# Transformer layer: LoRA attention with rotary embedding, then top-8 routed experts

A Trainium2 kernel in raw Bass, and a series of changes to it. Each change is traced through the code, then its result is given.

The kernel runs an attention block that writes its result to an internal DRAM tensor, then an experts block that reads it. In the experts block each batch of 512 tokens passes through 20 chunks of 128 hidden columns: 16 chunks of routed experts and 4 of shared ones. The tensor engine runs `up` a few chunks ahead of `down`, the scalar engine applies Silu, the vector engine weighs the result and rounds it to `gated_hi`, and GpSimd forms the remainder `gated_lo`. Normalisation, transposition and routing of the next batch are interleaved at fixed chunk steps of the present one. Each engine follows its own program, and counted semaphores order the ring slots, the PSUM tiles and the batches.

## The inputs

The reference program's inputs, by name, type and shape:

~~~text
L0_attn_x: float32 [16, 512, 128]
L0_attn_Wq: float32 [1024, 128]
L0_attn_Wk: float32 [256, 128]
L0_attn_Wv: float32 [256, 128]
L0_attn_Wo: float32 [128, 1024]
L0_attn_qA: float32 [8, 128]
L0_attn_qB: float32 [1024, 8]
L0_attn_kA: float32 [8, 128]
L0_attn_kB: float32 [256, 8]
L0_attn_vA: float32 [8, 128]
L0_attn_vB: float32 [256, 8]
L0_attn_oA: float32 [8, 1024]
L0_attn_oB: float32 [128, 8]
L0_ffn_router_w: float32 [128, 64]
L0_ffn_router_b: float32 [64]
L0_ffn_w1: float32 [64, 128, 32]
L0_ffn_b1: float32 [64, 32]
L0_ffn_w2: float32 [64, 32, 128]
L0_ffn_b2: float32 [64, 128]
L0_ffn_sw1: float32 [2, 128, 256]
L0_ffn_sb1: float32 [2, 256]
L0_ffn_sw2: float32 [2, 256, 128]
L0_ffn_sb2: float32 [2, 128]
~~~

## The kernel

This version passes the check below. Parts that the changes do not touch are left out, as marked.

~~~python
from contextlib import ExitStack
import concourse.bass as bass
from concourse import mybir
F32 = mybir.dt.float32
F32R = mybir.dt.float32r
ALU = mybir.AluOpType
ACT = mybir.ActivationFunctionType
AX_X = mybir.AxisListType.X
P = 128
NQ, NKV, HD, RANK = 16, 4, 64, 8
HALF = HD // 2
NE, EH, TOPK = 64, 32, 8
ES, HS = 2, 256
EPS = 1e-5
LORA_SCALE = 16 / RANK
QK_SCALE = HD ** -0.5
class Batch:
    def __init__(self, const, reg=None):
        self.const, self.reg = const, reg
        self.parity = const % 2
    def plus(self, n):
        return Batch(self.const + n, self.reg)
    def index(self):
        return self.const if self.reg is None else self.reg * 2 + self.const
    def nth(self, per_batch, k):
        base = self.const * per_batch + k
        return base if self.reg is None else self.reg * (2 * per_batch) + base
    def has(self, per_batch, k):
        return self.const * per_batch + k > 0
def attention_block(nc, ctx, args, x1_dram):
    x, Wq, Wk, Wv, Wo, qA, qB, kA, kB, vA, vB, oA, oB, cos_t, sin_t, ident_d, sel_d = args
    NB, S, D = x.shape
    TT = S // P
    UNITS = NQ * TT
    GROUPS = UNITS // 4
    PAIRS = NQ // 2
    QKV = (NQ + 2 * NKV) * HD
    OCH = QKV // P
    PROJ = TT * (QKV // 512)
    assert D == P and S == 512 and NB % 2 == 0 and NB >= 4
    def sb(name, shape, dt=F32):
        return ctx.enter_context(nc.sbuf_tensor(name, shape, dt))
    def psum(name):
        return ctx.enter_context(nc.psum_tensor(name, [P, 512], F32))
    def sem(name):
        return ctx.enter_context(nc.semaphore(name))
# ... lines 47 to 64 left out
    INV_ROWS = 32 + NQ
# ... lines 66 to 131 left out
    def unit(u):
        g = u // 4
        pair, half = g // 2, g % 2
        qt = 2 * half + u % 4 // 2
        return pair * 2 + u % 2, qt
    assert UNITS % 3 == 1
    def bank_of(u):
        return ps_prep if u == UNITS - 1 else ps_scores[u % 3]
    def before_in_bank(u):
        return u - 4 if u < 3 else u - 3
    def tile_and_columns(n):
        return n // 3, (2, 0, 1)[n % 3]
# ... lines 144 to 149 left out
    JOBS = len(jobs)
    job_of = {job: j for j, job in enumerate(jobs)}
    assert max(job_at) < UNITS - 4
    PREP_PE = 1 + JOBS
    ATTEND_AT = {1: (0,), 2: (1,), 3: (2, 3)}
    PREP_STATS, PREP_NORM, PREP_X = 1, 5, 7
    POST_INV, POST_SCALE = 2, 3
    POST_PROJ = POST_SCALE + PAIRS
    POST_Y = POST_PROJ + PAIRS
    POST_NORM = [POST_Y + 6 + 2 * t for t in range(TT)]
    POST_SUM = POST_NORM[-1] + 2
    PER_POST_PE = 1 + PAIRS + 1
    def lora_of(o):
        return 0 if o < 8 else 1 if o < 10 else 2
# ... lines 164 to 166 left out
    def slots(eng, slot):
        slot(Batch(0), first=True, left=NB - 1)
        slot(Batch(1), left=NB - 2)
        if NB > 4:
            with eng.Fori(0, NB // 2 - 2) as i:
                slot(Batch(2, i), left=2)
                slot(Batch(3, i), left=2)
        slot(Batch(NB - 2), left=1)
        slot(Batch(NB - 1), left=0)
    @block.sync
    def _(sp):
# ... lines 178 to 193 left out
        def load_x(c):
            sp.wait_ge(prep_dve, c.nth(1, 0))
            sp.dma_start(x_in[:], x_tiles[:, bass.ds(c.index() * TT, TT), :]).then_inc(x_loaded, 16)
        def store_x1(a):
            sp.wait_ge(x1_done, a.nth(1, 1))
            sp.dma_start(x1_tiles[:, bass.ds(a.index() * TT, TT), :], x1[:]).then_inc(x1_stored, 16)
        def load_x_again(a):
            if a.has(1, 0):
                sp.wait_ge(x1_done, a.nth(1, 0))
            sp.dma_start(x_again[:], x_tiles[:, bass.ds(a.index() * TT, TT), :]).then_inc(x_again_loaded, 16)
        def slot(b, left=0, first=False):
            if left >= 2:
                load_x(b.plus(2))
            if not first:
                load_x_again(b.plus(-1))
                store_x1(b.plus(-1))
# ... lines 210 to 214 left out
    @block.gpsimd
    def _(pool):
        nc.gpsimd.memset(minus_half[:], -0.5)
        nc.gpsimd.memset(eps[:], EPS).then_inc(ready_pool, 1)
        pool.wait_ge(ready_pool, 1)
        def rstd_of(which, b, stat, done, chain_value):
            pool.wait_ge(stat, b.nth(1, 1))
            nc.gpsimd.tensor_tensor(rstd[:, which, :], mean_var[:, which, :, 1], eps[:], ALU.add).then_inc(pool_chain, 1)
            pool.wait_ge(pool_chain, chain_value)
            nc.gpsimd.tensor_tensor(rstd[:, which, :], rstd[:, which, :], minus_half[:], ALU.pow).then_inc(done, 1)
        def rotate(c, n):
            heads = 8 if tile_and_columns(n)[1] < 2 else NKV
            c4 = rope_c[n % 2][:, 0:heads * HD].rearrange("p (h e i) -> p h e i", e=2, i=HALF)
            s4 = rope_s[n % 2][:, 0:heads * HD].rearrange("p (h e i) -> p h e i", e=2, i=HALF)
            pool.wait_ge(roped, c.nth(PROJ, n + 1))
            nc.gpsimd.tensor_tensor(c4[:, :, 0, :], c4[:, :, 0, :], s4[:, :, 1, :], ALU.subtract)
            nc.gpsimd.tensor_tensor(c4[:, :, 1, :], c4[:, :, 1, :], s4[:, :, 0, :], ALU.add).then_inc(rope_sum, 1)
        def slot(b, left=0, first=False):
            if left:
                rstd_of(0, b.plus(1), prep_stat, prep_rstd, 2 if first else b.nth(2, 1))
            for n in range(PROJ):
                if left:
                    rotate(b.plus(1), n)
                if n == 3 and not first:
                    rstd_of(1, b.plus(-1), post_stat, post_rstd, b.nth(2, 2 if left else 1))
# ... lines 240 to 244 left out
    @block.scalar
    def _(act):
        act.wait_ge(set_pe, 1)
        nc.scalar.activation(lora_b[:, 0:4, :], ps_scores[0][0:RANK, :], ACT.Copy, scale=LORA_SCALE)
        nc.scalar.activation(lora_b[:, 4:8, :], ps_scores[1][0:RANK, :], ACT.Copy, scale=LORA_SCALE)
        nc.scalar.activation(lora_b[:, 8:12, :], ps_scores[2][0:RANK, :], ACT.Copy, scale=LORA_SCALE)
        nc.scalar.activation(lora_b[:, 12, :], ps_turned[0][0:RANK, 0:P], ACT.Copy, scale=LORA_SCALE).then_inc(set_act, 1)
        act.wait_ge(set_pe, 2)
        for n in range(3):
            for c0, c1, is_v in ((0, 512, False),) if n < 2 else ((0, 256, False), (256, 512, True)):
# ... lines 255 to 259 left out
        ins.then_inc(set_act, 1)
        act.wait_ge(set_pe, 3)
        nc.scalar.activation(wo_t[:, 0:4, :], ps_turned[1][:].rearrange("p (c d) -> p c d", c=4), ACT.Copy)
        nc.scalar.activation(wo_t[:, 4:8, :], ps_out[:].rearrange("p (c d) -> p c d", c=4), ACT.Copy).then_inc(set_act, 1)
        def x_hi(c):
            act.wait_ge(prep_pe, c.nth(PREP_PE, 1))
            nc.scalar.activation(xt_hi[:], ps_prep[:], ACT.Copy).then_inc(xt_hi_done, 1)
        def stack_hi(c, j, n):
            tt, col = tile_and_columns(n)
            cols = slice(tt * P, tt * P + P)
            act.wait_ge(prep_pe, c.nth(PREP_PE, 1 + j + 1))
            for s in range(2):
                rows = slice(s * HD, s * HD + HD)
# ... lines 273 to 280 left out
        def exp(b, u):
            head, qt = unit(u)
            act.wait_ge(maxed, b.nth(UNITS, u + 1))
            if b.has(UNITS, u - 3):
                act.wait_ge(turned, b.nth(UNITS, u - 3))
            nc.scalar.activation(probs[:, u % 4, :], bank_of(u)[:], ACT.Exp,
                                 bias=neg_max[:, u % 4:u % 4 + 1],
                                 accum_out=sums[b.parity][:, qt, head:head + 1]).then_inc(exped, 1)
        def copy_turned(b, u):
            g = u // 4
            act.wait_ge(turned, b.nth(UNITS, u + 1))
            if u % 4 == 0 and b.has(GROUPS, g - 1):
                act.wait_ge(attended, b.nth(GROUPS, g - 1))
            qo = u % 4 // 2 * P
            nc.scalar.activation(probs_t[g % 2][:, u % 2, :, qo:qo + P],
                                 ps_turned[u % 2][:].rearrange("p (k q) -> p k q", k=4), ACT.Copy).then_inc(turned_out, 1)
        def copy_out(b, pair):
            act.wait_ge(attended, b.nth(GROUPS, 2 * pair + 2))
            if b.has(PAIRS, pair + 1 - PAIRS):
                act.wait_ge(projected, b.nth(PAIRS, pair + 1 - PAIRS))
            nc.scalar.activation(o_t[:, pair, :], ps_out[:], ACT.Copy).then_inc(o_copied, 1)
        def inverse_hi(a):
            act.wait_ge(post_pe, a.nth(PER_POST_PE, 1))
            nc.scalar.activation(inv_split[0:NQ, :], ps_post[0:NQ, :], ACT.Copy).then_inc(inv_hi_done, 1)
        def copy_y(a):
            act.wait_ge(projected, a.nth(PAIRS, PAIRS))
            nc.scalar.activation(y_t[:], ps_post[:], ACT.Copy).then_inc(y_copied, 1)
        def slot(b, left=0, first=False):
            for u in range(UNITS):
                if u % 8 == 4 and (u >= 12 or not first):
                    copy_out(b if u >= 12 else b.plus(-1), (u // 8 - 1) % PAIRS)
                if u + 2 < UNITS:
                    exp(b, u + 2)
                elif left:
                    exp(b.plus(1), u + 2 - UNITS)
                copy_turned(b, u)
                if not first and u == POST_INV:
                    inverse_hi(b.plus(-1))
                if not first and u == POST_Y:
                    copy_y(b.plus(-1))
                if left and u == PREP_X:
                    x_hi(b.plus(1))
                if left and u in job_at:
                    j, job = job_at[u]
                    if job[0] == "turn":
                        stack_hi(b.plus(1), j, job[1])
# ... lines 327 to 336 left out
    def _(dve):
# ... lines 338 to 345 left out
        def variance(which, src, stat):
            for t in range(TT):
                nc.vector.bn_stats(stats[:, which, t, :], src[:, t, :])
            dve.drain()
            for t in range(TT):
                last = nc.vector.bn_aggr(mean_var[:, which, t, :], stats[:, which, t, :])
            last.then_inc(stat, 1)
        def normalise(which, out, src, t):
            return nc.vector.tensor_scalar(out[:, t, :], src[:, t, :], mean_var[:, which, t, 0:1], rstd[:, which, t:t + 1],
                                           ALU.subtract, ALU.mult)
        def norm_x(c):
            dve.wait_ge(x_loaded, c.nth(16, 16))
            variance(0, x_in, prep_stat)
# ... lines 359 to 365 left out
        def x_lo(c):
            dve.wait_ge(xt_hi_done, c.nth(1, 1))
            nc.vector.tensor_tensor(xt_lo[:], ps_prep[:], xt_hi[:].bitcast(F32), ALU.subtract).then_inc(prep_free, 1)
        def rope_products(c, j, n):
# ... lines 370 to 380 left out
            nc.vector.tensor_tensor(rope_s[r][:, 0:width].rearrange("p (h i) -> p h i", i=HALF), src, sn,
                                    ALU.mult).then_inc(roped, 1)
        def stack_lo(c, n):
            tt, col = tile_and_columns(n)
# ... lines 385 to 398 left out
        def do_job(c, j, job):
            if job[0] == "proj":
                rope_products(c, j, job[1])
            else:
                stack_lo(c, job[1])
        def maxima(b, u):
            dve.wait_ge(scored, b.nth(UNITS, u + 1))
            if b.has(UNITS, u - 3):
                dve.wait_ge(exped, b.nth(UNITS, u - 3))
            nc.vector.reduce_max(neg_max[:, u % 4:u % 4 + 1], bank_of(u)[:], AX_X, negate=True).then_inc(maxed, 1)
        def inverse(a):
            dve.wait_ge(exped, a.nth(UNITS, UNITS))
            if a.has(PER_POST_PE, 1 - PER_POST_PE):
                dve.wait_ge(post_pe, a.nth(PER_POST_PE, 1 - PER_POST_PE))
            nc.vector.reciprocal(inv_sum[:], sums[a.parity][:]).then_inc(inv_done, 1)
        def inverse_lo(a):
            dve.wait_ge(inv_hi_done, a.nth(1, 1))
            nc.vector.tensor_tensor(inv_split[32:32 + NQ, :], ps_post[0:NQ, :], inv_split[0:NQ, :].bitcast(F32), ALU.subtract).then_inc(inv_lo_done, 1)
        def scale_out(a, pair):
            dve.wait_ge(post_pe, a.nth(PER_POST_PE, 2 + pair))
            dve.wait_ge(o_copied, a.nth(PAIRS, pair + 1))
            nc.vector.tensor_tensor(o_t[:, pair, :], o_t[:, pair, :], ps_post[:], ALU.mult).then_inc(scaled, 1)
        def y_stats(a):
            dve.wait_ge(post_pe, a.nth(PER_POST_PE, PER_POST_PE))
            variance(1, ps_post[:].rearrange("p (t d) -> p t d", t=TT), post_stat)
        def y_norm(a, t):
            if t == 0:
                dve.wait_ge(post_rstd, a.nth(1, 1))
                if a.has(16, 0):
                    dve.wait_ge(x1_stored, a.nth(16, 0))
            normalise(1, x1, ps_post[:].rearrange("p (t d) -> p t d", t=TT), t).then_inc(post_dve, 1)
        def residual(a):
            dve.wait_ge(post_dve, a.nth(TT, TT))
            dve.wait_ge(x_again_loaded, a.nth(16, 16))
            nc.vector.tensor_tensor(x1[:], x1[:], x_again[:], ALU.add).then_inc(x1_done, 1)
        def slot(b, left=0, first=False):
            for u in range(UNITS):
                if u + 3 < UNITS:
                    maxima(b, u + 3)
                elif left:
                    maxima(b.plus(1), u + 3 - UNITS)
                if left and u == PREP_STATS:
                    norm_x(b.plus(1))
                if left and u == PREP_NORM:
                    norm_x_out(b.plus(1))
                if left and u == PREP_X:
                    x_lo(b.plus(1))
                if left and u in job_at:
                    do_job(b.plus(1), *job_at[u])
                if not first:
                    a = b.plus(-1)
                    if u == 0:
                        inverse(a)
                    if u == POST_INV:
                        inverse_lo(a)
                    if POST_SCALE <= u < POST_SCALE + PAIRS:
                        scale_out(a, u - POST_SCALE)
                    if u == POST_Y + 2:
                        y_stats(a)
                    if u in POST_NORM:
                        y_norm(a, POST_NORM.index(u))
                    if u == POST_SUM:
                        residual(a)
# ... lines 462 to 480 left out
    def _(pe):
# ... lines 482 to 516 left out
        def do_job(c, j, job):
# ... lines 518 to 520 left out
            if job[0] == "proj":
                rows, cols = slice(tt * P, tt * P + P), slice(col * 512, col * 512 + 512)
                mm(ps_prep[:], xt_hi[:, rows], wqkv_hi[:, cols], start=True, stop=False)
                mm(ps_prep[:], xt_hi[:, rows], wqkv_lo[:, cols], start=False, stop=False)
                mm(ps_prep[:], xt_lo[:, rows], wqkv_hi[:, cols], start=False, stop=True).then_inc(prep_pe, 1)
            else:
                pe.wait_ge(rope_sum, c.nth(PROJ, n + 1))
# ... lines 528 to 530 left out
        def scores(b, u, left=1):
# ... lines 532 to 542 left out
            mm(out[:], q, k_stack[b.parity][:, head // 4, 0, :], start=True, stop=False)
            mm(out[:], q, k_stack[b.parity][:, head // 4, 1, :], start=False, stop=True).then_inc(scored, 1)
        def turn_probs(b, u):
            pe.wait_ge(exped, b.nth(UNITS, u + 1))
# ... lines 547 to 571 left out
        def spread_inverse(a, pair):
            if pair == 0:
                pe.wait_ge(inv_lo_done, a.nth(1, 1))
            else:
                pe.wait_ge(scaled, a.nth(PAIRS, pair))
            mm(ps_post[:], sel[:, pair * P:(pair + 1) * P], inv_split[:], start=True, stop=True).then_inc(post_pe, 1)
        def project(a, pair):
            pe.wait_ge(scaled, a.nth(PAIRS, PAIRS))
            mm(ps_post[:], wo_t[:, pair, :], o_t[:, pair, :], start=(pair == 0), stop=(pair == PAIRS - 1)).then_inc(projected, 1)
        def turn_y(a):
            pe.wait_ge(y_copied, a.nth(1, 1))
            for t in range(TT):
                last = turn(ps_post[:, t * P:(t + 1) * P], y_t[:, t * P:(t + 1) * P], ident[:])
            last.then_inc(post_pe, 1)
        def slot(b, left=0, first=False):
            for u in range(UNITS):
                turn_probs(b, u)
                if u + 3 < UNITS:
                    scores(b, u + 3, left)
                elif left:
                    scores(b.plus(1), u + 3 - UNITS)
                if u >= 4 or not first:
                    for k in ATTEND_AT.get(u % 4, ()):
                        attend(b if u >= 4 else b.plus(-1), (u // 4 - 1) % GROUPS, k)
                if left and u == PREP_X - 1:
                    turn_x(b.plus(1))
                if left and u in job_at:
                    do_job(b.plus(1), *job_at[u])
                if not first:
                    a = b.plus(-1)
                    if u == POST_INV - 1:
                        inverse_rows(a)
                    if POST_SCALE <= u < POST_SCALE + PAIRS:
                        spread_inverse(a, u - POST_SCALE)
                    if POST_PROJ <= u < POST_PROJ + PAIRS:
                        project(a, u - POST_PROJ)
                    if u == POST_Y + 1:
                        turn_y(a)
# ... lines 610 to 621 left out
            spread_inverse(a, pair)
        for pair in range(PAIRS):
            project(a, pair)
        turn_y(a)
def experts_block(nc, ctx, args, x1_dram, out):
    router_w, router_b, w1, b1, w2, b2, sw1, sb1, sw2, sb2, ident_d = args
    NB, S, D = x1_dram.shape
    TT = S // P
    EC = NE * EH // P
    EPC = P // EH
    SC = ES * HS // P
    CHUNKS = EC + SC
    assert D == P and CHUNKS % 4 == 0
    def sb(name, shape, dt=F32):
        return ctx.enter_context(nc.sbuf_tensor(name, shape, dt))
    def psum(name):
        return ctx.enter_context(nc.psum_tensor(name, [P, 512], F32))
    def sem(name):
        return ctx.enter_context(nc.semaphore(name))
    w1_sb = sb("w1_sb", [P, CHUNKS * P])
    w1_hi = sb("w1_hi", [P, CHUNKS * P], F32R)
    w1_lo = sb("w1_lo", [P, CHUNKS * P], F32R)
    w2_sb = sb("w2_sb", [P, CHUNKS, D])
    w2_hi = sb("w2_hi", [P, CHUNKS, D], F32R)
    w2_lo = sb("w2_lo", [P, CHUNKS, D], F32R)
# ... lines 647 to 651 left out
    b2_lo = sb("b2_lo", [P, D], F32R)
    router_sb = sb("router_sb", [P, NE])
    router_bias = sb("router_bias", [P, NE])
    spread_raw = sb("spread_raw", [P, EC * P])
    spread = sb("spread", [P, EC * P], F32R)
    ident2 = sb("ident2", [P, P])
    xe_in = sb("xe_in", [P, TT, D])
    xe_norm = sb("xe_norm", [P, TT, D])
    xe_t = sb("xe_t", [P, S])
    xe_hi = [sb(f"xe_hi{i}", [P, S], F32R) for i in range(2)]
    xe_lo = [sb(f"xe_lo{i}", [P, S], F32R) for i in range(2)]
    weight_t = [sb(f"weight_t{i}", [P, S], F32R) for i in range(2)]
    hidden = sb("hidden", [P, 4, S])
    gated = sb("gated", [P, 4, S])
    gated_hi = sb("gated_hi", [P, 4, S], F32R)
    gated_lo = sb("gated_lo", [P, 4, S], F32R)
    logits = sb("logits", [P, TT, NE])
    expo = sb("expo", [P, TT, NE])
    chosen = sb("chosen", [P, TT, NE])
    weights = sb("weights", [P, TT, NE])
    weight_split = sb("weight_split", [P, TT, 2, NE])
    top8 = sb("top8", [P, TT, TOPK])
    small = sb("small", [P, 5, TT])
    ye_t = sb("ye_t", [P, S])
    xe_again = sb("xe_again", [P, TT, D])
    out_sb = sb("out_sb", [P, TT, D])
    stats = sb("stats2", [P, 2, TT, 6])
    mean_var = sb("mean_var2", [P, 2, TT, 2])
# ... lines 680 to 706 left out
    weighted = sem("weighted")
    gated_hi_done = sem("gated_hi_done")
    gated_lo_done = sem("gated_lo_done")
    down_done = sem("down_done")
    ye_copied = sem("ye_copied")
    post_pe2 = sem("post_pe2")
    post_stat2 = sem("post_stat2")
    post_rstd2 = sem("post_rstd2")
    post_dve2 = sem("post_dve2")
    xe_again_loaded = sem("xe_again_loaded")
    out_done = sem("out_done")
    out_stored = sem("out_stored")
    N_STATS, N_OUT, N_TURN, N_SPLIT, R_LOGITS, R_SHIFT, R_EXP = 0, 2, 3, 4, 4, 5, 6
    R_PROBS, R_TOP, R_MATCH, R_PICK, R_WEIGH, R_LO, R_TURN, R_COPY = 8, 9, 10, 11, 12, 13, 14, 14
    Y_TURN, Y_STATS, Y_NORM, Y_SUM = 1, 3, 16, 18
    LEAD = 3
    PREP_PE = 3
    ROUTE = 11
    x1_tiles = x1_dram.rearrange("b (t p) d -> p (b t) d", p=P)
    out_tiles = out.rearrange("b (t p) d -> p (b t) d", p=P)
    block = ctx.enter_context(nc.Block())
    def slots(eng, slot):
        slot(Batch(0), first=True, left=NB - 1)
        slot(Batch(1), left=NB - 2)
        if NB > 4:
            with eng.Fori(0, NB // 2 - 2) as i:
                slot(Batch(2, i), left=2)
                slot(Batch(3, i), left=2)
        slot(Batch(NB - 2), left=1)
        slot(Batch(NB - 1), left=0)
    @block.sync
    def _(sp):
# ... lines 739 to 741 left out
        sp.dma_start(router_bias[:], router_b.partition_broadcast(P)).then_inc(loaded_small, 16)
        sp.dma_start(bias_rows[0:EC, :], b1.rearrange("(c e) h -> c (e h)", e=EPC)).then_inc(loaded_small, 16)
        sp.dma_start(bias_rows[EC:CHUNKS, :], sb1.rearrange("e (c h) -> (e c) h", h=P)).then_inc(loaded_small, 16)
        sp.dma_start(bias_rows[CHUNKS:CHUNKS + ES, :], sb2).then_inc(loaded_small, 16)
        sp.dma_start(b2_sb[0:NE, :], b2).then_inc(loaded_small, 16)
        sp.dma_start(b2_sb[NE:2 * NE, :], b2).then_inc(loaded_small, 16)
        sp.dma_start(w1_sb[:, 0:EC * P].rearrange("d (e h) -> d e h", e=NE), w1.rearrange("e d h -> d e h")).then_inc(loaded_w1, 16)
        sp.dma_start(w1_sb[:, EC * P:CHUNKS * P].rearrange("d (e h) -> d e h", e=ES), sw1.rearrange("e d h -> d e h")).then_inc(loaded_w1, 16)
        sp.dma_start(w2_sb[:, 0:EC, :], w2.rearrange("(c e) h d -> (e h) c d", e=EPC)).then_inc(loaded_w2, 16)
        sp.dma_start(w2_sb[:, EC:CHUNKS, :], sw2.rearrange("e (c h) d -> h (e c) d", h=P)).then_inc(loaded_w2, 16)
        def load_x1(c):
            sp.wait_ge(norm_dve, c.nth(1, 0))
            sp.dma_start(xe_in[:], x1_tiles[:, bass.ds(c.index() * TT, TT), :]).then_inc(xe_loaded, 16)
        def load_again(a):
            if a.has(1, 0):
                sp.wait_ge(out_done, a.nth(1, 0))
            sp.dma_start(xe_again[:], x1_tiles[:, bass.ds(a.index() * TT, TT), :]).then_inc(xe_again_loaded, 16)
        def store(a):
            sp.wait_ge(out_done, a.nth(1, 1))
            sp.dma_start(out_tiles[:, bass.ds(a.index() * TT, TT), :], out_sb[:]).then_inc(out_stored, 16)
        def slot(b, left=0, first=False):
            if left >= 2:
                load_x1(b.plus(2))
            if not first:
                load_again(b.plus(-1))
                store(b.plus(-1))
# ... lines 768 to 773 left out
    def _(pool):
        nc.gpsimd.memset(minus_half[:], -0.5)
        nc.gpsimd.memset(eps[:], EPS)
        nc.gpsimd.memset(spread_raw[:], 0.0).then_inc(set_pool, 1)
        pool.wait_ge(set_pool, 1)
        view = spread_raw[:].rearrange("p (c e h) -> p c e h", c=EC, e=EPC)
        for half in range(2):
            nc.gpsimd.affine_select(out=view, in_=view, compare_op=ALU.not_equal, fill=1.0, base=-half * NE,
                                    pattern=[[-EPC, EC], [-1, EPC], [0, EH]], channel_multiplier=1).then_inc(set_pool, 1)
            pool.wait_ge(set_pool, 2 + half)
        def rstd_of(which, b, stat, done, chain_value):
            pool.wait_ge(stat, b.nth(1, 1))
            nc.gpsimd.tensor_tensor(rstd[:, which, :], mean_var[:, which, :, 1], eps[:], ALU.add).then_inc(pool_chain2, 1)
            pool.wait_ge(pool_chain2, chain_value)
            nc.gpsimd.tensor_tensor(rstd[:, which, :], rstd[:, which, :], minus_half[:], ALU.pow).then_inc(done, 1)
        def gate_lo(b, c):
            pool.wait_ge(gated_hi_done, b.nth(CHUNKS, c + 1))
            if b.has(CHUNKS, c - 3):
                pool.wait_ge(down_done, b.nth(CHUNKS, c - 3))
            nc.gpsimd.tensor_tensor(gated_lo[:, c % 4, :], gated[:, c % 4, :], gated_hi[:, c % 4, :].bitcast(F32),
                                    ALU.subtract).then_inc(gated_lo_done, 1)
        def slot(b, left=0, first=False):
            for c in range(CHUNKS):
                if c + LEAD < CHUNKS:
                    gate_lo(b, c + LEAD)
                elif left:
                    gate_lo(b.plus(1), c + LEAD - CHUNKS)
                if left and c == N_STATS:
                    rstd_of(0, b.plus(1), norm_stat, norm_rstd, 2 if first else b.nth(2, 1))
                if not first and c == Y_STATS:
                    rstd_of(1, b.plus(-1), post_stat2, post_rstd2, b.nth(2, 2 if left else 1))
        rstd_of(0, Batch(0), norm_stat, norm_rstd, 1)
# ... lines 806 to 810 left out
    def _(act):
        act.wait_ge(set_pe2, 1)
        nc.scalar.activation(bias_cols[:], ps_y[0][:, 0:CHUNKS + ES], ACT.Copy).then_inc(set_act2, 1)
        act.wait_ge(set_act2, 1)
        act.wait_ge(set_dve2, 1)
        def copy_x(c):
            act.wait_ge(prep_pe2, c.nth(PREP_PE, 1))
            if c.has(2, 0):
                act.wait_ge(split_dve, c.nth(2, 0))
            nc.scalar.activation(xe_t[:], ps_prep[:], ACT.Copy).then_inc(xe_copied, 1)
        def activate(b, c):
            act.wait_ge(up_done, b.nth(CHUNKS, c + 1))
            if c < EC:
                if b.has(EC, max(c - 3, 0)):
                    act.wait_ge(weighted, b.nth(EC, max(c - 3, 0)))
                dst = hidden
            else:
                act.wait_ge(gated_lo_done, b.nth(CHUNKS, c - 3))
                dst = gated
            nc.scalar.activation(dst[:, c % 4, :], ps_hidden[c % 2][:], ACT.Silu, bias=bias_cols[:, c:c + 1]).then_inc(activated, 1)
        def exponentials(c):
            act.wait_ge(route_dve, c.nth(ROUTE, 3))
            nc.scalar.activation(expo[:], logits[:], ACT.Exp).then_inc(route_exp, 1)
        def copy_y(b):
            act.wait_ge(down_done, b.nth(CHUNKS, CHUNKS))
            if b.has(1, 0):
                act.wait_ge(post_pe2, b.nth(1, 0))
            nc.scalar.activation(ye_t[:], ps_y[b.parity][:], ACT.Identity, bias=sb2_sum[:, 0:1]).then_inc(ye_copied, 1)
        def slot(b, left=0, first=False):
            for c in range(CHUNKS):
                if not first and c == 0:
                    copy_y(b.plus(-1))
                if c + LEAD < CHUNKS:
                    activate(b, c + LEAD)
                elif left:
                    activate(b.plus(1), c + LEAD - CHUNKS)
                if left and c == N_TURN:
                    copy_x(b.plus(1))
                if left and c == R_EXP:
                    exponentials(b.plus(1))
        copy_x(Batch(0))
        exponentials(Batch(0))
        for c in range(LEAD):
            activate(Batch(0), c)
        slots(act, slot)
        copy_y(Batch(NB - 1))
    @block.vector
    def _(dve):
        def variance(which, src, stat):
            for t in range(TT):
                nc.vector.bn_stats(stats[:, which, t, :], src[:, t, :])
            dve.drain()
            for t in range(TT):
                last = nc.vector.bn_aggr(mean_var[:, which, t, :], stats[:, which, t, :])
            last.then_inc(stat, 1)
        def normalise(which, out, src, t):
            return nc.vector.tensor_scalar(out[:, t, :], src[:, t, :], mean_var[:, which, t, 0:1], rstd[:, which, t:t + 1],
                                           ALU.subtract, ALU.mult)
        def norm_x(c):
            dve.wait_ge(xe_loaded, c.nth(16, 16))
            variance(0, xe_in, norm_stat)
        def norm_out(c):
            dve.wait_ge(norm_rstd, c.nth(1, 1))
            if c.has(PREP_PE, 1 - PREP_PE):
# ... lines 875 to 877 left out
            last.then_inc(norm_dve, 1)
        def split_x(c):
            dve.wait_ge(xe_copied, c.nth(1, 1))
            if c.has(CHUNKS, -CHUNKS):
# ... lines 882 to 885 left out
        def per_token(k):
            return small[:, k, :].unsqueeze(2).to_broadcast([P, TT, NE])
        def shift_logits(c):
            dve.wait_ge(prep_pe2, c.nth(PREP_PE, 2))
            bias = router_bias[:].unsqueeze(1).to_broadcast([P, TT, NE])
            nc.vector.tensor_tensor(logits[:], ps_prep[:, 0:TT * NE].rearrange("p (t e) -> p t e", t=TT), bias, ALU.add).then_inc(route_dve, 1)
            dve.wait_ge(route_dve, c.nth(ROUTE, 1))
            nc.vector.reduce_max(small[:, 0, :], logits[:], AX_X, negate=True).then_inc(route_dve, 1)
            dve.wait_ge(route_dve, c.nth(ROUTE, 2))
            nc.vector.tensor_tensor(logits[:], logits[:], per_token(0), ALU.add).then_inc(route_dve, 1)
        def probabilities(c):
            dve.wait_ge(route_exp, c.nth(1, 1))
            nc.vector.reduce_sum(small[:, 1, :], expo[:], AX_X).then_inc(route_dve, 1)
            dve.wait_ge(route_dve, c.nth(ROUTE, 4))
            nc.vector.reciprocal(small[:, 2, :], small[:, 1, :]).then_inc(route_dve, 1)
            dve.wait_ge(route_dve, c.nth(ROUTE, 5))
            nc.vector.tensor_tensor(expo[:], expo[:], per_token(2), ALU.mult).then_inc(route_dve, 1)
        def top(c):
            dve.drain()
            for t in range(TT):
                last = nc.vector.max(top8[:, t, :], expo[:, t, :])
            last.then_inc(route_dve, 1)
        def match(c):
            dve.wait_ge(route_dve, c.nth(ROUTE, 7))
            nc.vector.reduce_sum(small[:, 3, :], top8[:], AX_X)
            for t in range(TT):
                last = nc.vector.match_replace(chosen[:, t, :], top8[:, t, :], expo[:, t, :], -1.0)
            last.then_inc(route_dve, 1)
        def pick(c):
            dve.wait_ge(route_dve, c.nth(ROUTE, 8))
            nc.vector.scalar_tensor_tensor(weights[:], chosen[:], 0.0, expo[:], ALU.is_lt, ALU.mult)
            nc.vector.reciprocal(small[:, 4, :], small[:, 3, :]).then_inc(route_dve, 1)
        def weigh(c):
            dve.wait_ge(route_dve, c.nth(ROUTE, 9))
            nc.vector.tensor_tensor(weights[:], weights[:], per_token(4), ALU.mult).then_inc(route_dve, 1)
            dve.wait_ge(route_dve, c.nth(ROUTE, 10))
            if c.has(PREP_PE, 0):
                dve.wait_ge(prep_pe2, c.nth(PREP_PE, 0))
            nc.vector.tensor_copy(weight_split[:, :, 0, :].bitcast(F32R), weights[:]).then_inc(weight_ready, 1)
        def weigh_lo(c):
            dve.wait_ge(weight_ready, c.nth(2, 1))
            nc.vector.tensor_tensor(weight_split[:, :, 1, :], weights[:], weight_split[:, :, 0, :], ALU.subtract).then_inc(weight_ready, 1)
        def copy_weights(c):
            dve.wait_ge(prep_pe2, c.nth(PREP_PE, 3))
            if c.has(CHUNKS, -CHUNKS):
                dve.wait_ge(down_done, c.nth(CHUNKS, -CHUNKS))
            nc.vector.tensor_copy(weight_t[c.parity][:], ps_prep[:]).then_inc(route_dve, 1)
        def weigh_hidden(b, c):
            dve.wait_ge(activated, b.nth(CHUNKS, c + 1))
            if b.has(CHUNKS, c - 3):
                dve.wait_ge(gated_lo_done, b.nth(CHUNKS, c - 3))
            nc.vector.tensor_tensor(gated[:, c % 4, :], hidden[:, c % 4, :], ps_weight[c % 3][:], ALU.mult).then_inc(weighted, 1)
        def gate(b, c):
            if c < EC:
                weigh_hidden(b, c)
                dve.wait_ge(weighted, b.nth(EC, c + 1))
            else:
                dve.wait_ge(activated, b.nth(CHUNKS, c + 1))
            if b.has(CHUNKS, c - 3):
                dve.wait_ge(down_done, b.nth(CHUNKS, c - 3))
            nc.vector.tensor_copy(gated_hi[:, c % 4, :], gated[:, c % 4, :]).then_inc(gated_hi_done, 1)
        def y_stats(a):
            dve.wait_ge(post_pe2, a.nth(1, 1))
            variance(1, ps_y[a.parity][:].rearrange("p (t d) -> p t d", t=TT), post_stat2)
        def y_norm(a):
            dve.wait_ge(post_rstd2, a.nth(1, 1))
            if a.has(16, 0):
                dve.wait_ge(out_stored, a.nth(16, 0))
            for t in range(TT):
                last = normalise(1, out_sb, ps_y[a.parity][:].rearrange("p (t d) -> p t d", t=TT), t)
            last.then_inc(post_dve2, 1)
        def y_sum(a):
            dve.wait_ge(post_dve2, a.nth(1, 1))
            dve.wait_ge(xe_again_loaded, a.nth(16, 16))
            nc.vector.tensor_tensor(out_sb[:], out_sb[:], xe_again[:], ALU.add).then_inc(out_done, 1)
        ROUTER = {N_STATS: norm_x, N_OUT: norm_out, N_SPLIT: split_x, R_SHIFT: shift_logits, R_PROBS: probabilities,
                  R_TOP: top, R_MATCH: match, R_PICK: pick, R_WEIGH: weigh, R_LO: weigh_lo, R_COPY: copy_weights}
        def slot(b, left=0, first=False):
            for c in range(CHUNKS):
                if c + LEAD < CHUNKS:
                    gate(b, c + LEAD)
                elif left:
                    gate(b.plus(1), c + LEAD - CHUNKS)
                if left and c in ROUTER:
                    ROUTER[c](b.plus(1))
                if not first and c == Y_STATS:
                    y_stats(b.plus(-1))
                if not first and c == Y_NORM:
                    y_norm(b.plus(-1))
                if not first and c == Y_SUM:
                    y_sum(b.plus(-1))
        c = Batch(0)
        dve.wait_ge(loaded_small, 8 * 16)
        norm_x(c)
        norm_out(c)
        dve.wait_ge(set_act2, 1)
        nc.vector.tensor_tensor(sb2_sum[:], bias_cols[:, CHUNKS:CHUNKS + 1], bias_cols[:, CHUNKS + 1:CHUNKS + 2], ALU.add).then_inc(set_dve2, 1)
        nc.vector.tensor_copy(b2_hi[:], b2_sb[:]).then_inc(set_dve2, 1)
        dve.wait_ge(set_dve2, 2)
# ... lines 985 to 993 left out
        dve.wait_ge(loaded_w1, 32)
        nc.vector.tensor_copy(w1_hi[:], w1_sb[:]).then_inc(set_dve2, 1)
        dve.wait_ge(set_dve2, 4)
        nc.vector.tensor_tensor(w1_lo[:], w1_sb[:], w1_hi[:].bitcast(F32), ALU.subtract).then_inc(set_dve2, 1)
        dve.wait_ge(set_pool, 3)
        nc.vector.tensor_copy(spread[:], spread_raw[:]).then_inc(set_dve2, 1)
        dve.wait_ge(loaded_w2, 32)
        nc.vector.tensor_copy(w2_hi[:], w2_sb[:]).then_inc(set_dve2, 1)
        dve.wait_ge(set_dve2, 7)
        nc.vector.tensor_tensor(w2_lo[:], w2_sb[:], w2_hi[:].bitcast(F32), ALU.subtract).then_inc(set_dve2, 1)
        copy_weights(c)
        for k in range(LEAD):
            gate(c, k)
        slots(dve, slot)
        y_stats(Batch(NB - 1))
        y_norm(Batch(NB - 1))
        y_sum(Batch(NB - 1))
    @block.tensor
    def _(pe):
        mm, turn = nc.tensor.matmul, nc.tensor.transpose
        def turn_x(c):
            pe.wait_ge(norm_dve, c.nth(1, 1))
            if c.has(ROUTE, 0):
                pe.wait_ge(route_dve, c.nth(ROUTE, 0))
            for t in range(TT):
                last = turn(ps_prep[:, t * P:(t + 1) * P], xe_norm[:, t, :], ident2[:])
            last.then_inc(prep_pe2, 1)
        def make_logits(c):
            pe.wait_ge(xe_copied, c.nth(1, 1))
            for t in range(TT):
                last = mm(ps_prep[:, t * NE:(t + 1) * NE], xe_t[:, t * P:(t + 1) * P], router_sb[:], start=True, stop=True)
            last.then_inc(prep_pe2, 1)
        def turn_weights(c):
            pe.wait_ge(weight_ready, c.nth(2, 2))
            for t in range(TT):
                last = turn(ps_prep[:, t * P:(t + 1) * P], weight_split[:, t, :, :].rearrange("p a e -> p (a e)"), ident2[:])
            last.then_inc(prep_pe2, 1)
        def up(b, c):
# ... lines 1032 to 1034 left out
            if b.has(CHUNKS, c - 1):
                pe.wait_ge(activated, b.nth(CHUNKS, c - 1))
            if c < EC:
                if b.has(EC, max(c - 2, 0)):
                    pe.wait_ge(weighted, b.nth(EC, max(c - 2, 0)))
                mm(ps_weight[c % 3][:], spread[:, c * P:(c + 1) * P], weight_t[b.parity][:], start=True, stop=True)
            cols = slice(c * P, (c + 1) * P)
            out = ps_hidden[c % 2][:]
            mm(out, w1_hi[:, cols], xe_hi[b.parity][:], start=True, stop=False)
            mm(out, w1_hi[:, cols], xe_lo[b.parity][:], start=False, stop=False)
            mm(out, w1_lo[:, cols], xe_hi[b.parity][:], start=False, stop=True).then_inc(up_done, 1)
        def down(b, c):
            out = ps_y[b.parity][:]
            if c == 0:
                if b.has(1, -1):
                    pe.wait_ge(post_dve2, b.nth(1, -1))
                mm(out, b2_hi[:], weight_t[b.parity][:], start=True, stop=False)
                mm(out, b2_lo[:], weight_t[b.parity][:], start=False, stop=False)
            pe.wait_ge(gated_hi_done, b.nth(CHUNKS, c + 1))
            mm(out, w2_hi[:, c, :], gated_hi[:, c % 4, :], start=False, stop=False)
            mm(out, w2_lo[:, c, :], gated_hi[:, c % 4, :], start=False, stop=False)
            pe.wait_ge(gated_lo_done, b.nth(CHUNKS, c + 1))
            mm(out, w2_hi[:, c, :], gated_lo[:, c % 4, :], start=False, stop=(c == CHUNKS - 1)).then_inc(down_done, 1)
        def turn_y(a):
            pe.wait_ge(ye_copied, a.nth(1, 1))
            for t in range(TT):
                last = turn(ps_y[a.parity][:, t * P:(t + 1) * P], ye_t[:, t * P:(t + 1) * P], ident2[:])
            last.then_inc(post_pe2, 1)
        def slot(b, left=0, first=False):
            for c in range(CHUNKS):
                down(b, c)
                if c + LEAD < CHUNKS:
                    up(b, c + LEAD)
                elif left:
                    up(b.plus(1), c + LEAD - CHUNKS)
                if left and c == N_TURN:
                    turn_x(b.plus(1))
                if left and c == R_LOGITS:
                    make_logits(b.plus(1))
                if left and c == R_TURN:
                    turn_weights(b.plus(1))
                if not first and c == Y_TURN:
                    turn_y(b.plus(-1))
# ... lines 1078 to 1090 left out
def layer_kernel(nc, x, Wq, Wk, Wv, Wo, qA, qB, kA, kB, vA, vB, oA, oB, router_w, router_b,
                 w1, b1, w2, b2, sw1, sb1, sw2, sb2, cos_t, sin_t, ident_d, sel_d, out):
    x1_dram = nc.dram_tensor("x_after_attention", x.shape, F32, kind="Internal").ap()
    with ExitStack() as ctx:
        attention_block(nc, ctx, (x, Wq, Wk, Wv, Wo, qA, qB, kA, kB, vA, vB, oA, oB, cos_t, sin_t, ident_d, sel_d), x1_dram)
    with ExitStack() as ctx:
        experts_block(nc, ctx, (router_w, router_b, w1, b1, w2, b2, sw1, sb1, sw2, sb2, ident_d), x1_dram, out)
_INS = ['L0_attn_x', 'L0_attn_Wq', 'L0_attn_Wk', 'L0_attn_Wv', 'L0_attn_Wo', 'L0_attn_qA', 'L0_attn_qB', 'L0_attn_kA',
# ... lines 1099 to 1104 left out
    def tiled(a):
        return np.ascontiguousarray(a.astype(np.float32).reshape(seq // P, P, HALF).transpose(1, 0, 2))
# ... lines 1107 to 1110 left out
def kernel(**inputs):
# ... lines 1112 to 1119 left out
    args = [nc.dram_tensor(name, a.shape, _mybir.dt.from_np(a.dtype), kind="ExternalInput").ap()
            for name, a in arrays.items()]
    args.append(nc.dram_tensor("out_0_dram", shape, _mybir.dt.float32, kind="ExternalOutput").ap())
# ... lines 1123 to 1126 left out
~~~

## The check

Each version is built for the chip and then run in the instruction-level simulator with its race detector on. The run must end, and the outputs must be finite and agree with the reference within bounds. A version can fail by a data race (a PSUM bank conflict among them), a semaphore race, a deadlock, NaN or inf, wrong values, a read of memory that it has not written, or a refusal by the build. The simulator fills memory that was never written with NaN and refuses most reads of bytes that still belong to an earlier tile.

## Change 1, to the kernel above

~~~diff
--- before.py
+++ after.py
@@ -631,7 +631,9 @@
     EPC = P // EH
     SC = ES * HS // P
     CHUNKS = EC + SC
-    assert D == P and CHUNKS % 4 == 0
+    LEAD = 4
+    RING = LEAD + 1
+    assert D == P and CHUNKS % RING == 0
     def sb(name, shape, dt=F32):
         return ctx.enter_context(nc.sbuf_tensor(name, shape, dt))
     def psum(name):
@@ -661,10 +663,10 @@
     xe_hi = [sb(f"xe_hi{i}", [P, S], F32R) for i in range(2)]
     xe_lo = [sb(f"xe_lo{i}", [P, S], F32R) for i in range(2)]
     weight_t = [sb(f"weight_t{i}", [P, S], F32R) for i in range(2)]
-    hidden = sb("hidden", [P, 4, S])
-    gated = sb("gated", [P, 4, S])
-    gated_hi = sb("gated_hi", [P, 4, S], F32R)
-    gated_lo = sb("gated_lo", [P, 4, S], F32R)
+    hidden = sb("hidden", [P, RING, S])
+    gated = sb("gated", [P, RING, S])
+    gated_hi = sb("gated_hi", [P, RING, S], F32R)
+    gated_lo = sb("gated_lo", [P, RING, S], F32R)
     logits = sb("logits", [P, TT, NE])
     expo = sb("expo", [P, TT, NE])
     chosen = sb("chosen", [P, TT, NE])
@@ -788,9 +790,9 @@
             nc.gpsimd.tensor_tensor(rstd[:, which, :], rstd[:, which, :], minus_half[:], ALU.pow).then_inc(done, 1)
         def gate_lo(b, c):
             pool.wait_ge(gated_hi_done, b.nth(CHUNKS, c + 1))
-            if b.has(CHUNKS, c - 3):
-                pool.wait_ge(down_done, b.nth(CHUNKS, c - 3))
-            nc.gpsimd.tensor_tensor(gated_lo[:, c % 4, :], gated[:, c % 4, :], gated_hi[:, c % 4, :].bitcast(F32),
+            if b.has(CHUNKS, c + 1 - RING):
+                pool.wait_ge(down_done, b.nth(CHUNKS, c + 1 - RING))
+            nc.gpsimd.tensor_tensor(gated_lo[:, c % RING, :], gated[:, c % RING, :], gated_hi[:, c % RING, :].bitcast(F32),
                                     ALU.subtract).then_inc(gated_lo_done, 1)
         def slot(b, left=0, first=False):
             for c in range(CHUNKS):
@@ -821,13 +823,13 @@
         def activate(b, c):
             act.wait_ge(up_done, b.nth(CHUNKS, c + 1))
             if c < EC:
-                if b.has(EC, max(c - 3, 0)):
-                    act.wait_ge(weighted, b.nth(EC, max(c - 3, 0)))
+                if b.has(EC, max(c + 1 - RING, 0)):
+                    act.wait_ge(weighted, b.nth(EC, max(c + 1 - RING, 0)))
                 dst = hidden
             else:
-                act.wait_ge(gated_lo_done, b.nth(CHUNKS, c - 3))
+                act.wait_ge(gated_lo_done, b.nth(CHUNKS, c + 1 - RING))
                 dst = gated
-            nc.scalar.activation(dst[:, c % 4, :], ps_hidden[c % 2][:], ACT.Silu, bias=bias_cols[:, c:c + 1]).then_inc(activated, 1)
+            nc.scalar.activation(dst[:, c % RING, :], ps_hidden[c % 2][:], ACT.Silu, bias=bias_cols[:, c:c + 1]).then_inc(activated, 1)
         def exponentials(c):
             act.wait_ge(route_dve, c.nth(ROUTE, 3))
             nc.scalar.activation(expo[:], logits[:], ACT.Exp).then_inc(route_exp, 1)
@@ -932,18 +934,18 @@
             nc.vector.tensor_copy(weight_t[c.parity][:], ps_prep[:]).then_inc(route_dve, 1)
         def weigh_hidden(b, c):
             dve.wait_ge(activated, b.nth(CHUNKS, c + 1))
-            if b.has(CHUNKS, c - 3):
-                dve.wait_ge(gated_lo_done, b.nth(CHUNKS, c - 3))
-            nc.vector.tensor_tensor(gated[:, c % 4, :], hidden[:, c % 4, :], ps_weight[c % 3][:], ALU.mult).then_inc(weighted, 1)
+            if b.has(CHUNKS, c + 1 - RING):
+                dve.wait_ge(gated_lo_done, b.nth(CHUNKS, c + 1 - RING))
+            nc.vector.tensor_tensor(gated[:, c % RING, :], hidden[:, c % RING, :], ps_weight[c % 3][:], ALU.mult).then_inc(weighted, 1)
         def gate(b, c):
             if c < EC:
                 weigh_hidden(b, c)
                 dve.wait_ge(weighted, b.nth(EC, c + 1))
             else:
                 dve.wait_ge(activated, b.nth(CHUNKS, c + 1))
-            if b.has(CHUNKS, c - 3):
-                dve.wait_ge(down_done, b.nth(CHUNKS, c - 3))
-            nc.vector.tensor_copy(gated_hi[:, c % 4, :], gated[:, c % 4, :]).then_inc(gated_hi_done, 1)
+            if b.has(CHUNKS, c + 1 - RING):
+                dve.wait_ge(down_done, b.nth(CHUNKS, c + 1 - RING))
+            nc.vector.tensor_copy(gated_hi[:, c % RING, :], gated[:, c % RING, :]).then_inc(gated_hi_done, 1)
         def y_stats(a):
             dve.wait_ge(post_pe2, a.nth(1, 1))
             variance(1, ps_y[a.parity][:].rearrange("p (t d) -> p t d", t=TT), post_stat2)
@@ -958,16 +960,17 @@
             dve.wait_ge(post_dve2, a.nth(1, 1))
             dve.wait_ge(xe_again_loaded, a.nth(16, 16))
             nc.vector.tensor_tensor(out_sb[:], out_sb[:], xe_again[:], ALU.add).then_inc(out_done, 1)
-        ROUTER = {N_STATS: norm_x, N_OUT: norm_out, N_SPLIT: split_x, R_SHIFT: shift_logits, R_PROBS: probabilities,
-                  R_TOP: top, R_MATCH: match, R_PICK: pick, R_WEIGH: weigh, R_LO: weigh_lo, R_COPY: copy_weights}
+        ROUTER = [(N_STATS, norm_x), (N_OUT, norm_out), (N_SPLIT, split_x), (R_SHIFT, shift_logits), (R_PROBS, probabilities),
+                  (R_TOP, top), (R_MATCH, match), (R_PICK, pick), (R_WEIGH, weigh), (R_LO, weigh_lo), (R_COPY, copy_weights)]
         def slot(b, left=0, first=False):
             for c in range(CHUNKS):
                 if c + LEAD < CHUNKS:
                     gate(b, c + LEAD)
                 elif left:
                     gate(b.plus(1), c + LEAD - CHUNKS)
-                if left and c in ROUTER:
-                    ROUTER[c](b.plus(1))
+                for step, stage in ROUTER:
+                    if left and c == step:
+                        stage(b.plus(1))
                 if not first and c == Y_STATS:
                     y_stats(b.plus(-1))
                 if not first and c == Y_NORM:
@@ -1051,10 +1054,10 @@
                 mm(out, b2_hi[:], weight_t[b.parity][:], start=True, stop=False)
                 mm(out, b2_lo[:], weight_t[b.parity][:], start=False, stop=False)
             pe.wait_ge(gated_hi_done, b.nth(CHUNKS, c + 1))
-            mm(out, w2_hi[:, c, :], gated_hi[:, c % 4, :], start=False, stop=False)
-            mm(out, w2_lo[:, c, :], gated_hi[:, c % 4, :], start=False, stop=False)
+            mm(out, w2_hi[:, c, :], gated_hi[:, c % RING, :], start=False, stop=False)
+            mm(out, w2_lo[:, c, :], gated_hi[:, c % RING, :], start=False, stop=False)
             pe.wait_ge(gated_lo_done, b.nth(CHUNKS, c + 1))
-            mm(out, w2_hi[:, c, :], gated_lo[:, c % 4, :], start=False, stop=(c == CHUNKS - 1)).then_inc(down_done, 1)
+            mm(out, w2_hi[:, c, :], gated_lo[:, c % RING, :], start=False, stop=(c == CHUNKS - 1)).then_inc(down_done, 1)
         def turn_y(a):
             pe.wait_ge(ye_copied, a.nth(1, 1))
             for t in range(TT):
~~~

The change gives hidden, gated, gated_hi and gated_lo RING = 5 slots, rewrites their indices and waits in terms of RING, and turns ROUTER into a list that is scanned. Two things are to be checked: whether each `c + 1 - RING` wait covers the last reader of the slot being overwritten, also across batches, and whether the lead left by the later `LEAD = 3` fits RING in every engine.

`EC` is 16 and `CHUNKS` is 20, so with `RING` 5 the slot of chunk c last held chunk c - 5, and as 20 % 5 is 0, chunk 0 of a batch follows chunk 15 in slot 0. `gate` and `gate_lo` wait for `down_done` 20b + c - 4, which the last matmul of chunk c - 5 adds; the Trainium skill's page "TensorE: Matmul & The Clock Gate" states that MATMULs complete in program order. Writers of `gated` wait for the same count of `gated_lo_done`, and `gate_lo` had itself waited for `gated_hi_done`, so both readers are finished. `hidden` serves chunks 0 to 15; for chunks 0 to 4 `max(c + 1 - RING, 0)` asks for 16b, every `weighted` of the earlier batches.

The later `LEAD = 3` leaves `RING` at 5. At step c `gate(b, c + 3)` waits for `down_done` c - 1, added by `down(b, c - 2)` two steps back, and `activate(b, c + 3)` needs, besides its `up_done`, `weighted` c - 1 or `gated_lo_done` c - 1. Chunks c to c + 3 occupy four of five slots. The eleven `ROUTER` steps 0, 2, 4, 5 and 8 to 14 are distinct, so the scan calls each stage once.

Verdict: it passes the check.

Result: the version passed the check.

## Change 2, on top of change 1

~~~diff
--- before.py
+++ after.py
@@ -718,10 +718,9 @@
     xe_again_loaded = sem("xe_again_loaded")
     out_done = sem("out_done")
     out_stored = sem("out_stored")
-    N_STATS, N_OUT, N_TURN, N_SPLIT, R_LOGITS, R_SHIFT, R_EXP = 0, 2, 3, 4, 4, 5, 6
-    R_PROBS, R_TOP, R_MATCH, R_PICK, R_WEIGH, R_LO, R_TURN, R_COPY = 8, 9, 10, 11, 12, 13, 14, 14
+    N_STATS, N_OUT, N_TURN, N_SPLIT, R_LOGITS, R_SHIFT, R_EXP = 0, 2, 4, 5, 5, 6, 6
+    R_PROBS, R_TOP, R_MATCH, R_PICK, R_WEIGH, R_LO, R_TURN, R_COPY = 7, 8, 9, 10, 11, 11, 12, 13
     Y_TURN, Y_STATS, Y_NORM, Y_SUM = 1, 3, 16, 18
-    LEAD = 3
     PREP_PE = 3
     ROUTE = 11
     x1_tiles = x1_dram.rearrange("b (t p) d -> p (b t) d", p=P)
~~~

The change deletes the later `LEAD = 3`, so that the lead becomes 4, and moves the preparation and routing steps to other chunk positions. Two things are to be checked: whether up and gate running four chunks ahead wait only on work that other engines reach earlier, and whether weigh and weigh_lo at the shared step 11, then turn_weights and copy_weights, keep their order before up reads weight_t.

At step c the tensor engine runs `down(b, c)`, then `up(b, c + 4)`. `down` needs `gated_hi_done` and `gated_lo_done` c + 1, made at step c - 4; `up` needs `activated` c + 3 from step c - 2 and `weighted` c + 2 from step c - 3. `activate(b, c + 4)` follows that `up`. `gate(b, c + 4)` follows that activation and needs `down_done` c, from step c - 1, and, in `weigh_hidden`, `gated_lo_done` c, from step c - 5. Each of these waits points to an earlier step or to an engine earlier in the same step. At step 6 `exponentials` waits for `shift_logits`, but stands after `activate(b, 10)`, all that the vector engine needs from it there.

`R_WEIGH` and `R_LO` are both 11, and the scan meets `weigh` before `weigh_lo` in the list. For batch n, `weigh` brings `weight_ready` to 2n + 1, for which `weigh_lo` waits; 2n + 2 releases `turn_weights` at step 12, whose `prep_pe2` 3n + 3 releases `copy_weights` at 13. That copy first waits for `down_done` 20(n - 1), after the last readers of this parity. `up(b.plus(1), 0)`, whose code the diff leaves alone, comes only at step 16.

Verdict: it passes the check.

Result: the version passed the check.

## Change 3, on top of change 1

This one passes the check and is taken as given; a later change starts from it.

~~~diff
--- before.py
+++ after.py
@@ -830,6 +830,14 @@
                 act.wait_ge(gated_lo_done, b.nth(CHUNKS, c + 1 - RING))
                 dst = gated
             nc.scalar.activation(dst[:, c % RING, :], ps_hidden[c % 2][:], ACT.Silu, bias=bias_cols[:, c:c + 1]).then_inc(activated, 1)
+        def gate_hi(b, c):
+            if c < EC:
+                act.wait_ge(weighted, b.nth(EC, c + 1))
+            else:
+                act.wait_ge(activated, b.nth(CHUNKS, c + 1))
+            if b.has(CHUNKS, c + 1 - RING):
+                act.wait_ge(down_done, b.nth(CHUNKS, c + 1 - RING))
+            nc.scalar.activation(gated_hi[:, c % RING, :], gated[:, c % RING, :], ACT.Copy).then_inc(gated_hi_done, 1)
         def exponentials(c):
             act.wait_ge(route_dve, c.nth(ROUTE, 3))
             nc.scalar.activation(expo[:], logits[:], ACT.Exp).then_inc(route_exp, 1)
@@ -846,6 +854,10 @@
                     activate(b, c + LEAD)
                 elif left:
                     activate(b.plus(1), c + LEAD - CHUNKS)
+                if c + LEAD - 1 < CHUNKS:
+                    gate_hi(b, c + LEAD - 1)
+                elif left:
+                    gate_hi(b.plus(1), c + LEAD - 1 - CHUNKS)
                 if left and c == N_TURN:
                     copy_x(b.plus(1))
                 if left and c == R_EXP:
@@ -854,6 +866,8 @@
         exponentials(Batch(0))
         for c in range(LEAD):
             activate(Batch(0), c)
+        for c in range(LEAD - 1):
+            gate_hi(Batch(0), c)
         slots(act, slot)
         copy_y(Batch(NB - 1))
     @block.vector
@@ -937,15 +951,6 @@
             if b.has(CHUNKS, c + 1 - RING):
                 dve.wait_ge(gated_lo_done, b.nth(CHUNKS, c + 1 - RING))
             nc.vector.tensor_tensor(gated[:, c % RING, :], hidden[:, c % RING, :], ps_weight[c % 3][:], ALU.mult).then_inc(weighted, 1)
-        def gate(b, c):
-            if c < EC:
-                weigh_hidden(b, c)
-                dve.wait_ge(weighted, b.nth(EC, c + 1))
-            else:
-                dve.wait_ge(activated, b.nth(CHUNKS, c + 1))
-            if b.has(CHUNKS, c + 1 - RING):
-                dve.wait_ge(down_done, b.nth(CHUNKS, c + 1 - RING))
-            nc.vector.tensor_copy(gated_hi[:, c % RING, :], gated[:, c % RING, :]).then_inc(gated_hi_done, 1)
         def y_stats(a):
             dve.wait_ge(post_pe2, a.nth(1, 1))
             variance(1, ps_y[a.parity][:].rearrange("p (t d) -> p t d", t=TT), post_stat2)
@@ -964,10 +969,10 @@
                   (R_TOP, top), (R_MATCH, match), (R_PICK, pick), (R_WEIGH, weigh), (R_LO, weigh_lo), (R_COPY, copy_weights)]
         def slot(b, left=0, first=False):
             for c in range(CHUNKS):
-                if c + LEAD < CHUNKS:
-                    gate(b, c + LEAD)
-                elif left:
-                    gate(b.plus(1), c + LEAD - CHUNKS)
+                if c + LEAD < EC:
+                    weigh_hidden(b, c + LEAD)
+                elif left and c + LEAD >= CHUNKS:
+                    weigh_hidden(b.plus(1), c + LEAD - CHUNKS)
                 for step, stage in ROUTER:
                     if left and c == step:
                         stage(b.plus(1))
@@ -1006,7 +1011,7 @@
         nc.vector.tensor_tensor(w2_lo[:], w2_sb[:], w2_hi[:].bitcast(F32), ALU.subtract).then_inc(set_dve2, 1)
         copy_weights(c)
         for k in range(LEAD):
-            gate(c, k)
+            weigh_hidden(c, k)
         slots(dve, slot)
         y_stats(Batch(NB - 1))
         y_norm(Batch(NB - 1))
~~~

## Change 4, on top of change 3

~~~diff
--- before.py
+++ after.py
@@ -718,10 +718,9 @@
     xe_again_loaded = sem("xe_again_loaded")
     out_done = sem("out_done")
     out_stored = sem("out_stored")
-    N_STATS, N_OUT, N_TURN, N_SPLIT, R_LOGITS, R_SHIFT, R_EXP = 0, 2, 3, 4, 4, 5, 6
+    N_STATS, N_OUT, N_TURN, N_SPLIT, R_LOGITS, R_SHIFT, R_EXP = 0, 2, 4, 5, 5, 6, 7
     R_PROBS, R_TOP, R_MATCH, R_PICK, R_WEIGH, R_LO, R_TURN, R_COPY = 8, 9, 10, 11, 12, 13, 14, 14
     Y_TURN, Y_STATS, Y_NORM, Y_SUM = 1, 3, 16, 18
-    LEAD = 3
     PREP_PE = 3
     ROUTE = 11
     x1_tiles = x1_dram.rearrange("b (t p) d -> p (b t) d", p=P)
@@ -866,8 +865,6 @@
         exponentials(Batch(0))
         for c in range(LEAD):
             activate(Batch(0), c)
-        for c in range(LEAD - 1):
-            gate_hi(Batch(0), c)
         slots(act, slot)
         copy_y(Batch(NB - 1))
     @block.vector
~~~

The change deletes the later `LEAD = 3`, so that the lead becomes 4, moves five preparation steps one chunk later, and removes the scalar engine's gate_hi prologue loop. Two things are to be checked: whether gate_hi still runs for every chunk of Batch(0) before down and gate_lo need its gated_hi_done count, and whether activate in the first slot can complete without work that waits on a later gate_hi.

With `LEAD` 4 the slot calls `gate_hi(b, c + LEAD - 1)`, so step 0 begins at chunk 3. The prologue loop that would now give chunks 0 to 2 of Batch(0) is deleted, and the slot's other branch reaches chunks 0 to 2 only for `b.plus(1)`. `gated_hi_done` is therefore 0 when the scalar engine enters its first slot.

At step 0 the tensor engine runs `down(b, 0)`, which waits for `gated_hi_done` 1; `up(b, 4)` stands behind it. The scalar engine's step 0 begins with `activate(b, 4)`, which waits for `up_done` 5, the increment of that `up`. `gate_hi(b, 3)`, the first that could add to `gated_hi_done`, stands behind `activate(b, 4)`. The circle is `down` 0, `gate_hi` 3, `activate` 4, `up` 4, `down` 0.

The rest stop around it: `gate_lo` of chunk 0 also needs `gated_hi_done` 1, `weigh_hidden(b, 4)` needs `activated` 5, and sync needs `norm_dve` 2 from the vector engine behind it. A second fault is that chunk 3's increment would be counted as chunk 0's, over slots never written; the circle is met first, since no `gate_hi` ever issues.

Verdict: it deadlocks.

Result: the version deadlocked.

~~~text
DeadlockException: Deadlock detected!
simulate(): machine quiescent with 25 timeline(s) still parked — deadlock:
  core 0 I-11868: parked on SemWait { wait: SyncWait { sync_type: semaphore, id: 146, ant_name: Some("norm_dve"), wait_mode: sem_ge_imm, wait_value: Some(2), wait_reg: None }, receive_overhead_ns: 0 }
  core 0 I-11961: parked on SemWait { wait: SyncWait { sync_type: semaphore, id: 159, ant_name: Some("gated_hi_done"), wait_mode: sem_ge_imm, wait_value: Some(1), wait_reg: None }, receive_overhead_ns: 35 }
  core 0 I-11963: parked on DeviceAcquire { device: Engine { engine: Pool, component: WAIT_STAGE }, role: OTHER, parts: DeviceParts { mask: 65535, mode: 0 } }
  core 0 I-11965: parked on DeviceAcquire { device: Engine { engine: Pool, component: WAIT_STAGE }, role: OTHER, parts: DeviceParts { mask: 65535, mode: 0 } }
[cut]
~~~

## Change 5, on top of change 2

~~~diff
--- before.py
+++ after.py
@@ -718,8 +718,8 @@
     xe_again_loaded = sem("xe_again_loaded")
     out_done = sem("out_done")
     out_stored = sem("out_stored")
-    N_STATS, N_OUT, N_TURN, N_SPLIT, R_LOGITS, R_SHIFT, R_EXP = 0, 2, 4, 5, 5, 6, 6
-    R_PROBS, R_TOP, R_MATCH, R_PICK, R_WEIGH, R_LO, R_TURN, R_COPY = 7, 8, 9, 10, 11, 11, 12, 13
+    N_STATS, N_OUT, N_TURN, N_SPLIT, R_LOGITS, R_SHIFT, R_EXP = 0, 2, 5, 6, 6, 6, 6
+    R_PROBS, R_TOP, R_MATCH, R_PICK, R_WEIGH, R_LO, R_TURN, R_COPY = 7, 8, 9, 10, 11, 11, 13, 13
     Y_TURN, Y_STATS, Y_NORM, Y_SUM = 1, 3, 16, 18
     PREP_PE = 3
     ROUTE = 11
~~~

The change moves turn_x, split_x, make_logits, shift_logits and turn_weights one chunk or none later, so that more steps share chunks 6 and 13. Two things are to be checked: whether at chunk 6 make_logits, split_x, shift_logits and exponentials can finish in each engine's program order without a cycle, and whether turn_weights and copy_weights, both at chunk 13, complete before up needs the next batch's weight_t.

`turn_x` and `copy_x` now stand at step 5, after `norm_out` at 2. At step 6 the tensor engine runs `down(b, 6)`, `up(b, 10)` and `make_logits`, which waits for `xe_copied` from scalar step 5. The scalar engine runs `activate(b, 10)`, then `exponentials`. The vector engine runs `gate(b, 10)`, needing that activation, then scans the list: `split_x` comes before `shift_logits`, so two entries at step 6 both run. `split_x` needs `xe_copied`, `shift_logits` needs `make_logits`, and its third `route_dve` releases `exponentials`. The scalar engine's part of `gate(b, 10)` precedes its own wait, so the order is finite. `probabilities` waits for `route_exp` at step 7.

At step 13 the tensor engine runs `down(b, 13)` and `up(b, 17)` before `turn_weights`, which needs both `weight_ready` increments from vector step 11, where the list puts `weigh` before `weigh_lo`. The vector engine's `gate(b, 17)` needs `down_done` 13 from step 12 and `activate(b, 17)`, and so that `up`, which stands before `turn_weights`; `copy_weights` then waits for the third `prep_pe2` of the batch, added by `turn_weights`. `up(b.plus(1), 0)`, whose code and waits the diff leaves alone, is issued at step 16, three steps after, and nothing at step 13 waits on it.

Verdict: it passes the check.

Result: the version passed the check.
